# A change to a kernel

A Trainium2 kernel in raw Bass. Each change is traced through the code before it is run; then its result is given, and at the end why.

## The inputs

From the reference program:

~~~python
kernel_name = 'mk_seq_postln_d1_jaxref_r4_6ea101'
~~~

The reference program's inputs, by name, type and shape:

~~~text
L0_attn_u: float32 [1, 4096, 512]
L0_attn_W_in: float32 [512, 2320]
L0_attn_conv_w: float32 [4, 1280]
L0_attn_conv_b: float32 [1280]
L0_attn_dt_bias: float32 [16]
L0_attn_A_log: float32 [16]
L0_attn_D: float32 [16]
L0_attn_norm_scale: float32 [1024]
L0_attn_W_out: float32 [1024, 512]
L0_ffn_W_up: float32 [2048, 512]
L0_ffn_b_up: float32 [2048]
L0_ffn_W_down: float32 [256, 2048]
L0_ffn_b_down: float32 [256]
L0_ffn_W_q: float32 [1024, 256]
L0_ffn_keys: float32 [8, 64, 2, 64]
L0_ffn_down_embed: float32 [4096, 256]
L0_ffn_up_embed: float32 [4096, 512]
~~~

## The kernel

This version passes the check below. Parts that the changes do not touch are left out, as marked.

~~~python
from contextlib import ExitStack
import numpy as np
import concourse.bass as bass
from concourse import mybir
F32 = mybir.dt.float32
U32 = mybir.dt.uint32
ALU = mybir.AluOpType
ACT = mybir.ActivationFunctionType
AX = mybir.AxisListType
P = 128
T = 4096
D = 512
DI = 1024
NS = 128
NH = 16
HD = 64
TAPS = 4
CONV = DI + 2 * NS
DPROJ = 2 * DI + 2 * NS + NH
DC = 2048
DP = 256
EH = 8
TOP = 8
NK = 64
HALF = 64
NE = NK * NK
ROW = DP + D
NT = T // P
KD = D // P
KC = CONV // P
KX = DI // P
PARTS = 3
KU = DC // P
DMA_SCRATCH = 8192
KP = DP // P
RING = 13
PICKS = EH * TOP
NG = 2 * EH
DTB = 8
EPS = 1e-5
BANK = 512
DIAGS = 4
GROUPS = ("DD", "PPPD", "DD", "DDD", "PPD", "DDD", "DD", "DDD", "PDDD", "DDD", "DDD", "DDDD", "PDD", "PPPD", "PP", "PDD", "PPPP", "D", "DDD", "PPPD", "D", "PDD")
NEW = 4
LAG = 2
NGRP = len(GROUPS)
FIRST = [sum(len(x) for x in GROUPS[:g]) for g in range(NGRP + 1)]
KINDS = "".join(GROUPS)
PE_ROWS = [k for k in range(PICKS) if KINDS[k] == "P"]
DVE_ROWS = [k for k in range(PICKS) if KINDS[k] == "D"]
PE_GRPS = [g for g in range(NGRP) if "P" in GROUPS[g]]
NPG = len(PE_GRPS)
assert FIRST[NGRP] == PICKS and FIRST[NEW] < RING
def signal_of(k):
    return PE_GRPS.index(max(g for g in PE_GRPS if FIRST[g] <= k)) + 1
def rows_of(g, kind):
    return [k for k in range(FIRST[g], FIRST[g + 1]) if KINDS[k] == kind]
def build(nc, uT, u, W_in, W_out, W_upT, W_downT, W_q, keysT, embed, consts, iota8, conv_w, conv_b,
          dt_bias, A_log, D_cols, norm_cols, b_up, b_down, out):
    with ExitStack() as ctx:
        def sb(name, shape, dt=F32):
            return ctx.enter_context(nc.sbuf_tensor(name, shape, dt))
        def sem(name):
            return ctx.enter_context(nc.semaphore(name))
        w_in = sb("w_in", [P, KD, DPROJ])
        w_out = sb("w_out", [P, KX, D])
        w_up = sb("w_up", [P, KD, DC])
        w_down = sb("w_down", [P, KU, DP])
        w_key = sb("w_key", [P, KP, NG * NK])
        cst = sb("cst", [P, 4, P])
        ident, later, upto, ones = (cst[:, n, :] for n in range(4))
        xskip = sb("xskip", [P, KX, P])
        iota = sb("iota", [P, TOP])
        taps = sb("taps", [P, KC, TAPS])
        cbias = sb("cbias", [P, KC])
        dcol = sb("dcol", [P, KX])
        ncol = sb("ncol", [P, KX])
        bup = sb("bup", [P, KU])
        bdown = sb("bdown", [P, DP])
        small = sb("small", [P, 3, NH])
        steps = sb("steps", [P, NT, NH])
        epsc = sb("epsc", [P, 1])
        ring = sb("ring", [P, RING, ROW])
        ut = sb("ut", [P, D])
        h = sb("h", [P, DP])
        raw = sb("raw", [P, KC, TAPS - 1 + P])
# ... lines 87 to 104 left out
        pk = place[:, 0, :, :]
        idx = sb("idx", [P, 2, PICKS], U32)
        prob = sb("prob", [P, EH, TOP])
        psm = sb("psm", [P, 2, EH])
        hcur = sb("hcur", [P, DP])
        acc = sb("acc", [P, 2, D])
        zp = sb("zp", [P, PICKS])
        raised = sb("raised", [P, EH, TOP])
        coef = sb("coef", [P, PICKS])
        diag_c = sb("diag_c", [P, DIAGS, P])
        st6b = sb("st6b", [P, 6])
        mvb = sb("mvb", [P, 2])
        smb = sb("smb", [P, 2])
        uT_v = ut[:, :].rearrange("p (k c) -> p k c", k=KD)
        prob_v = prob[:, :, :].rearrange("p n k -> p (n k)")
        ixy = v1[:, :, :].rearrange("p (b n) k -> p b (n k)", b=2)
        btok, cbm = bcb[:, 0, :], bcb[:, 1, :]
        y = xdt
        yT = xdec
        h1T = seg
        u_tok = zs[:, D:DI]
        x1T = zs[:, 0:D].rearrange("p (k c) -> p k c", k=KD)
        hT = zs[:, D + DP:DI].rearrange("p (k c) -> p k c", k=KP)
        allsc = xdt[:, 0:BANK].rearrange("p (n c) -> p n c", n=EH)
        hot = xdt[:, :].rearrange("p (g k a) -> p g k a", g=NG, a=TOP)
        x1_new = xdt[:, 0:D]
        total, obuf = acc[:, 0, :], acc[:, 1, :]
        bank = [ctx.enter_context(nc.psum_tensor(f"bank{n}", [P, BANK], F32)) for n in range(8)]
        Z_BANKS, SEG_BANKS, XT_BANKS, MISC, YOFF_BANKS = (0, 2), (4, 1, 0, 2), (4, 1), 0, (2, 0)
        Y_BANKS, ST_BANKS, YT_BANKS, OP, XBC_BANKS = (6, 7), (4, 1), (2, 0), 6, (7, 2, 0)
        X1T, UP_BANKS, DOWN, HT, SIM_BANKS, SUM = 6, (4, 1, 7, 2), 6, 6, (7, 6), 5
        running = bank[3]
        XR_BANKS = (4, 1, 4)
        stage = ring[:, :, :].rearrange("p a b -> p (a b)")
        WQ_END = NG * DP + NG * NK
        wq_stage = stage[0:HALF, 0:NG * DP].rearrange("p (g c) -> p g c", g=NG)
        key_stage = stage[0:HALF, NG * DP:WQ_END].rearrange("p (g c) -> p g c", g=NG)
        u_stage = [stage[:, a:a + DTB * D].rearrange("p (t k c) -> p t k c", t=DTB, k=KD) for a in (WQ_END, 0)]
        KEY_BANKS, dt_banks = (0, 1, 2, 4), (3, 5)
        dt_stage = [acc[:, 1, :], x1[:, :]]
        soft_buf = {0: [acc[:, 0, n * P:(n + 1) * P] for n in range(3)],
                    1: [acc[:, 0, 0:3 * P], acc[:, 1, 0:3 * P], diag_c[:, 0:3, :].rearrange("p a b -> p (a b)")]}
        soft_tiles = {0: slice(0, DTB), 1: slice(DTB, NT)}
        w_small, wdt_in, wz_in = sem("w_small"), sem("wdt_in"), sem("wz_in")
        w_in_in, w_out_in, w_up_in, w_down_in, wq_in = (
            sem(n) for n in ("w_in_in", "w_out_in", "w_up_in", "w_down_in", "wq_in"))
        ublk_in, ut_in, utok_in = [sem("ublk_in0"), sem("ublk_in1")], sem("ut_in"), sem("utok_in")
        row_in = [sem(f"row_in{n}") for n in range(RING)]
        out_done = sem("out_done")
        zeroed, const_made, expa_made = sem("zeroed"), sem("const_made"), sem("expa_made")
        keyw_mm, keyw_out = sem("keyw_mm"), sem("keyw_out")
        dt_mm, dt_copied, dt_turned, dt_raw, dt_act, dt_dve = (
            sem(n) for n in ("dt_mm", "dt_copied", "dt_turned", "dt_raw", "dt_act", "dt_dve"))
        xbc_mm, z_mm, seg_mm, xT_mm, cb_mm, yoff_mm, y_mm, st_mm = (
            sem(n) for n in ("xbc_mm", "z_mm", "seg_mm", "xT_mm", "cb_mm", "yoff_mm", "y_mm", "st_mm"))
        yT_mm, op_mm, x1T_mm, h1_mm, hp_mm, hT_mm, sim_mm, row_pe = (
            sem(n) for n in ("yT_mm", "op_mm", "x1T_mm", "h1_mm", "hp_mm", "hT_mm", "sim_mm", "row_pe"))
        hist_ok, raw_ok, tap_ok, xc_ok, z_ok, am_ok, e_ok, dec_ok = (
            sem(n) for n in ("hist_ok", "raw_ok", "tap_ok", "xc_ok", "z_ok", "am_ok", "e_ok", "dec_ok"))
        xr_mm, xr_ok, skip_ok = sem("xr_mm"), sem("xr_ok"), sem("skip_ok")
        h1_copied, h1_turned = sem("h1_copied"), sem("h1_turned")
        yT_ok, sq_ok, rms_ok, ln_ok, x1T_ok, h1_ok, hT_ok, exp_ok, hcur_ok, coef_ok, diag_ok, ln2_ok, saved_ok = (
            sem(n) for n in ("yT_ok", "sq_ok", "rms_ok", "ln_ok", "x1T_ok", "h1_ok", "hT_ok", "exp_ok", "hcur_ok",
                             "coef_ok", "diag_ok", "ln2_ok", "saved_ok"))
        cur_ok, conv_ok, cbm_ok, xdt_ok, g_ok, xdec_ok, yoff_ok, y_half, y_ok, dcy_ok, st_ok, rr_ok, bn_ok, x1_ok, h_ok = (
            sem(n) for n in ("cur_ok", "conv_ok", "cbm_ok", "xdt_ok", "g_ok", "xdec_ok", "yoff_ok", "y_half", "y_ok",
                             "dcy_ok", "st_ok", "rr_ok", "bn_ok", "x1_ok", "h_ok"))
        top1_ok, found_ok, pair_ok, top2_ok, pick_ok, ixy_ok, idx_ok, soft_ok, dot_ok, row_used, sum_ok, r2_ok, o_ok = (
            sem(n) for n in ("top1_ok", "found_ok", "pair_ok", "top2_ok", "pick_ok", "ixy_ok", "idx_ok", "soft_ok", "dot_ok",
                             "row_used", "sum_ok", "r2_ok", "o_ok"))
        block = ctx.enter_context(nc.Block())
        @block.sync
        def _(sp):
            def load_u_block(b):
                sp.dma_start(u_stage[b % 2], uT[b * DTB:(b + 1) * DTB].rearrange("t p (k c) -> p t k c", k=KD))\
                    .then_inc(ublk_in[b % 2], 16)
            sp.dma_start(wq_stage, W_q.rearrange("(g n) c -> n g c", n=HALF)).then_inc(wq_in, 16)
            sp.dma_start(key_stage, keysT).then_inc(wq_in, 16)
            load_u_block(0)
            sp.dma_start(ut[:, :], uT[0]).then_inc(ut_in, 16)
            sp.wait_ge(keyw_mm, 4)
            sp.wait_ge(dt_mm, 2)
            load_u_block(1)
            for b in range(2, NT // DTB):
                sp.wait_ge(dt_mm, 2 * b - 2)
                load_u_block(b)
            sp.wait_ge(y_ok, 2)
            sp.dma_start(u_tok, u[0]).then_inc(utok_in, 16)
            def load_ut(i):
                sp.wait_ge(z_mm, 2 * i)
                sp.dma_start(ut[:, :], uT[bass.ds(i, 1)].rearrange("t p c -> p (t c)")).then_inc(ut_in, 16)
            def load_u(i):
                sp.wait_ge(y_ok, 2 * i + 2)
                sp.dma_start(u_tok, u[bass.ds(i, 1)].rearrange("t p c -> p (t c)")).then_inc(utok_in, 16)
            def store(t):
                sp.wait_ge(o_ok, t + 1)
                sp.dma_start(out[bass.ds(t, 1)].rearrange("t p c -> p (t c)"), obuf).then_inc(out_done, 16)
            load_ut(1)
            load_u(1)
            load_ut(2)
            for i in range(2, NT - 1):
                load_u(i)
                load_ut(i + 1)
                store(i - 2)
            load_u(NT - 1)
            store(NT - 3)
            store(NT - 2)
            store(NT - 1)
            sp.wait_ge(out_done, 16 * NT + 16)
        @block.gpsimd
        def _(pool):
            pool.memset(epsc[:, :], EPS).then_inc(zeroed, 1)
            pool.memset(smb[:, :], 0.0).then_inc(out_done, 16)
            pool.memset(state[:, :], 0.0).then_inc(zeroed, 1)
            pool.memset(raw[:, :, 0:TAPS - 1], 0.0).then_inc(zeroed, 1)
            def gathers(t, half, first):
                pool.wait_ge(idx_ok, t + 1)
                for k in range(PICKS):
                    j, of = (k - RING, t) if k >= RING else (max(range(k, PICKS, RING)), t - 1)
                    if k >= RING or not first:
                        if j in PE_ROWS:
                            pool.wait_ge(row_pe, NPG * of + signal_of(j))
                        else:
                            pool.wait_ge(row_used, len(DVE_ROWS) * of + DVE_ROWS.index(j) + 1)
                    pool.indirect_dma_start(
                        out=ring[:, k % RING, :], out_offset=None, in_=embed,
                        in_offset=bass.IndirectOffsetOnAxis(ap=idx[:, half, k:k + 1], axis=0))\
                        .then_inc(row_in[k % RING], 16)
            gathers(0, 0, True)
            for j in range(0, (NT - 2) // 2):
                gathers(2 * j + 1, 1, False)
                gathers(2 * j + 2, 0, False)
            gathers(NT - 1, 1, False)
        @block.tensor
        def _(pe):
# ... lines 240 to 271 left out
            pe.wait_ge(w_in_in, 16)
            def xbc_proj(i, first, part):
                if part == 0:
                    pe.wait_ge(ut_in, 16 * i + 16)
                if part == 2:
                    pe.wait_ge(xr_ok, 3 * i + 1)
                elif not first:
                    pe.wait_ge(st_ok, 2 * i - 1 + part)
                lo, hi = part * BANK, min(part * BANK + BANK, CONV)
                for k in range(KD):
                    m = pe.matmul(bank[XR_BANKS[part]][:, 0:hi - lo], uT_v[:, k, :], w_in[:, k, DI + lo:DI + hi],
                                  start=(k == 0), stop=(k == KD - 1))
                m.then_inc(xr_mm, 1)
            def turn_xbc(i, first, part):
                pe.wait_ge(xr_ok, 3 * i + part + 1)
                if not first:
                    if part == 0:
                        pe.wait_ge(y_ok, 2 * i)
                    else:
                        pe.wait_ge(yT_ok, 2 * i)
                for c in range(4 * part, min(4 * part + 4, KC)):
                    m = pe.transpose(bank[XBC_BANKS[part]][:, (c % 4) * P:(c % 4 + 1) * P], seg[:, c, :], ident)
                m.then_inc(xbc_mm, 1)
            def z_proj(i, b):
                if b == 0:
                    pe.wait_ge(tap_ok, PARTS * (i + 1))
                for k in range(KD):
                    m = pe.matmul(bank[Z_BANKS[b]][:, :], uT_v[:, k, :], w_in[:, k, b * BANK:(b + 1) * BANK],
                                  start=(k == 0), stop=(k == KD - 1))
                m.then_inc(z_mm, 1)
            def step_sums(i, b):
                if b >= 2:
                    pe.wait_ge(z_ok, 2 * i + b - 1)
                pe.wait_ge(am_ok, 4 * i + b + 1)
                pe.matmul(bank[SEG_BANKS[b]][:, :], later, seg[:, 4 * b:4 * b + 4, :],
                          start=True, stop=True).then_inc(seg_mm, 1)
# ... lines 308 to 352 left out
            def state_in(i):
                pe.wait_ge(dec_ok, 4 * i + 4)
                for b in range(2):
                    pe.wait_ge(xdec_ok, 2 * i + b + 1)
                    pe.matmul(bank[ST_BANKS[b]][:, :], btok, xdec[:, b * BANK:(b + 1) * BANK],
                              start=True, stop=True).then_inc(st_mm, 1)
            def turn_y(i):
                pe.wait_ge(y_ok, 2 * i + 2)
                for c in range(KX):
                    m = pe.transpose(bank[YT_BANKS[c // 4]][:, (c % 4) * P:(c % 4 + 1) * P], y[:, c * P:(c + 1) * P],
                                     ident)
                    if c % 4 == 3:
                        m.then_inc(yT_mm, 1)
            def out_proj(i, first, b):
                if first and b == 0:
                    pe.wait_ge(const_made, KX)
                pe.wait_ge(yT_ok, 2 * i + b + 1)
                for c in range(4 * b, 4 * b + 4):
                    m = pe.matmul(bank[OP][:, :], yT[:, c * P:(c + 1) * P], w_out[:, c, :],
                                  start=(c == 0), stop=(c == KX - 1))
                if b == 1:
                    m.then_inc(op_mm, 1)
            def turn_x1(i):
                pe.wait_ge(x1_ok, i + 1)
                for k in range(KD):
                    m = pe.transpose(bank[X1T][:, k * P:(k + 1) * P], x1_new[:, k * P:(k + 1) * P], ident)
                m.then_inc(x1T_mm, 1)
            def up_proj(i, b, first, ahead):
                if b == 0:
                    if first:
                        pe.wait_ge(w_up_in, 16)
                    pe.wait_ge(x1T_ok, i + 1)
                if b < 2:
                    pe.wait_ge(st_ok, 2 * i + b + 1)
                elif ahead:
                    pe.wait_ge(tap_ok, PARTS * (i + 1) + b - 1)
                for k in range(KD):
                    m = pe.matmul(bank[UP_BANKS[b]][:, :], x1T[:, k, :], w_up[:, k, b * BANK:(b + 1) * BANK],
                                  start=(k == 0), stop=(k == KD - 1))
                m.then_inc(h1_mm, 1)
            def turn_up(i, b):
                pe.wait_ge(h1_copied, 4 * i + b + 1)
                for c in range(4):
                    m = pe.transpose(bank[UP_BANKS[b]][:, c * P:(c + 1) * P], h1[:, b % 2, c * P:(c + 1) * P], ident)
                m.then_inc(h1_turned, 1)
            def down_proj(i, b, first, ahead):
                if b == 0:
                    if first:
                        pe.wait_ge(w_down_in, 16)
                pe.wait_ge(h1_ok, 4 * i + b + 1)
                for c in range(4 * b, 4 * b + 4):
                    m = pe.matmul(bank[DOWN][:, 0:DP], h1T[:, c, :], w_down[:, c, :],
                                  start=(c == 0), stop=(c == KU - 1))
                if b == 3:
                    m.then_inc(hp_mm, 1)
            def turn_h(i, ahead):
                pe.wait_ge(h_ok, i + 1)
                for c in range(KP):
                    m = pe.transpose(bank[HT][:, c * P:(c + 1) * P], h[:, c * P:(c + 1) * P], ident)
                m.then_inc(hT_mm, 1)
            def key_scores(i, b):
                if b == 0:
                    pe.wait_ge(hT_ok, i + 1)
                for c in range(KP):
                    m = pe.matmul(bank[SIM_BANKS[b]][:, :], hT[:, c, :], w_key[:, c, b * BANK:(b + 1) * BANK],
                                  start=(c == 0), stop=(c == KP - 1))
                m.then_inc(sim_mm, 1)
            def weighted(t, g, first):
                for k in rows_of(g, "P"):
                    n = PE_ROWS.index(k)
                    pe.wait_ge(diag_ok, len(PE_ROWS) * t + n + 1)
                    if n == 0 and not first:
                        pe.wait_ge(sum_ok, 3 * t - 2)
                    m = pe.matmul(bank[SUM][:, :], diag_c[:, (len(PE_ROWS) * t + n) % DIAGS, :], ring[:, k % RING, DP:ROW],
                                  start=(n == 0), stop=(n == len(PE_ROWS) - 1))
                if rows_of(g, "P"):
                    m.then_inc(row_pe, 1)
            def tile(i, first, ahead):
                def old(*which):
                    for g in which:
                        if not first:
                            weighted(i - 1, g, False)
                def new(*which):
                    for g in which:
                        weighted(i, g, first)
                if ahead:
                    xbc_proj(i + 1, False, 0)
# ... lines 440 to 480 left out
                    y_diag(i + 1, False, 0)
                    y_diag(i + 1, False, 1)
                old(18, 19)
                if ahead:
                    state_in(i + 1)
                    turn_y(i + 1)
                old(20, 21)
                if ahead:
                    out_proj(i + 1, False, 0)
                new(0)
                if ahead:
                    out_proj(i + 1, False, 1)
                new(1, 2, 3)
            xbc_proj(0, True, 0)
            xbc_proj(0, True, 1)
            xbc_proj(0, True, 2)
            turn_xbc(0, True, 0)
            turn_xbc(0, True, 1)
            turn_xbc(0, True, 2)
# ... lines 500 to 515 left out
            out_proj(0, True, 1)
            dt_proj(3)
            turn_dt(3)
            tile(0, True, True)
            for i in range(1, NT - 1):
                tile(i, False, True)
            tile(NT - 1, False, False)
            for g in range(NEW, NGRP):
                weighted(NT - 1, g, False)
        @block.scalar
        def _(act):
            w_in_k = W_in.rearrange("(k p) n -> p k n", p=P)
            act.dma_start(w_in[:, :, DPROJ - NH:DPROJ], w_in_k[:, :, DPROJ - NH:DPROJ]).then_inc(wdt_in, 16)
            act.dma_start(small[:, 0, :], dt_bias).then_inc(w_small, 16)
            act.dma_start(small[:, 1, :], A_log).then_inc(w_small, 16)
            act.dma_start(cst[:, :, :], consts).then_inc(w_small, 16)
            act.dma_start(iota[:, :], iota8).then_inc(w_small, 16)
            act.dma_start(taps[:, :, :], conv_w).then_inc(w_small, 16)
            act.dma_start(cbias[:, :], conv_b).then_inc(w_small, 16)
# ... lines 535 to 540 left out
            def copy_dt(b):
                for half in range(2):
                    act.wait_ge(dt_mm, 2 * b + half + 1)
                    act.activation(dt_stage[half][0:NH, :], bank[dt_banks[half]][0:NH, :], ACT.Copy).then_inc(dt_copied, 1)
            def soft_parts(n):
                act.wait_ge(dt_raw, 1 if n == 0 else NT // DTB)
                act.activation(soft_buf[n][0].rearrange("p (t c) -> p t c", c=NH), steps[:, soft_tiles[n], :], ACT.Abs)\
                    .then_inc(dt_act, 1)
                act.wait_ge(dt_act, 2 * n + 1)
                act.activation(soft_buf[n][0], soft_buf[n][0], ACT.Exp, scale=-1.0).then_inc(dt_act, 1)
            copy_dt(0)
            act.dma_start(w_out[:, :, :], W_out.rearrange("(k p) n -> p k n", p=P)).then_inc(w_out_in, 16)
# ... lines 553 to 556 left out
            def coefs(t, g):
                if g == 0:
                    act.wait_ge(soft_ok, 4 * t + 4)
                act.wait_ge(dot_ok, NGRP * t + g + 1)
                for k in range(FIRST[g], FIRST[g + 1]):
                    m = act.activation(coef[:, k:k + 1], prob_v[:, k:k + 1], ACT.Silu, scale=zp[:, k:k + 1])
                m.then_inc(coef_ok, 1)
                mine = rows_of(g, "P")
                if mine:
                    act.wait_ge(coef_ok, NGRP * t + g + 1)
                for k in mine:
                    n = PE_ROWS.index(k)
                    if len(PE_ROWS) * t + n >= DIAGS:
                        act.wait_ge(row_pe, NPG * (t - (n < DIAGS)) + signal_of(PE_ROWS[n - DIAGS]))
                    act.activation(diag_c[:, (len(PE_ROWS) * t + n) % DIAGS, :], ident, ACT.Copy, scale=coef[:, k:k + 1]).then_inc(diag_ok, 1)
            def history(i):
                act.wait_ge(conv_ok, PARTS * 3 * i)
                act.activation(raw[:, :, 0:TAPS - 1], raw[:, :, P:P + TAPS - 1], ACT.Copy).then_inc(hist_ok, 1)
                act.wait_ge(hist_ok, i)
                act.wait_ge(y_mm, i)
            def xbc_copy(i, part):
                act.wait_ge(xr_mm, 3 * i + part + 1)
                n = min(4, KC - 4 * part)
                act.activation(seg[:, 4 * part:4 * part + n, :],
                               bank[XR_BANKS[part]][:, 0:n * P].rearrange("p (a c) -> p a c", a=n), ACT.Copy)\
                    .then_inc(xr_ok, 1)
            def inputs(i, b):
                n = min(4, KC - 4 * b)
                at = bank[XBC_BANKS[b]]
                act.wait_ge(xbc_mm, 3 * i + b + 1)
                act.activation(raw[:, 4 * b:4 * b + n, TAPS - 1:],
                               at[:, 0:n * P].rearrange("p (a c) -> p a c", a=n), ACT.Copy).then_inc(raw_ok, 1)
                for c in range(4 * b, 4 * b + n):
                    m = act.activation(xc[:, c, :], at[:, (c % 4) * P:(c % 4 + 1) * P], ACT.Identity,
                                       bias=cbias[:, c:c + 1], scale=taps[:, c, TAPS - 1:TAPS])
                m.then_inc(tap_ok, 1)
            def conv_silu(i):
                act.wait_ge(conv_ok, PARTS * 3 * (i + 1))
                act.activation(xc[:, :, :], xc[:, :, :], ACT.Silu).then_inc(xc_ok, 1)
            def skip_term(i):
                act.wait_ge(xc_ok, i + 1)
                for c in range(KX):
                    m = act.activation(xskip[:, c, :], xc[:, c, :], ACT.Copy, scale=dcol[:, c:c + 1])
                m.then_inc(skip_ok, 1)
            def masked_steps(i, which, first):
                act.wait_ge(cur_ok, 2 * i + 2)
                if not first:
                    act.wait_ge(hp_mm, i)
                for hh in which:
                    m = act.activation(seg[:, hh, :], upto, ACT.Copy, scale=cur[:, 1, hh:hh + 1])
                    if hh % 4 == 3:
                        m.then_inc(am_ok, 1)
            def gates(i, first):
                for b in range(2):
                    act.wait_ge(z_mm, 2 * i + b + 1)
                    if b == 0 and not first:
                        act.wait_ge(sim_mm, 2 * i)
                    act.activation(zs[:, b * BANK:(b + 1) * BANK], bank[Z_BANKS[b]][:, :], ACT.Silu).then_inc(z_ok, 1)
            def decays(i, first):
# ... lines 616 to 628 left out
            def end_decay(i, which):
                act.wait_ge(xdt_ok, 2 * i + 2)
                act.wait_ge(dec_ok, 4 * i + 3)
                for hh in which:
                    m = act.activation(xdec[:, hh * HD:(hh + 1) * HD], xdt[:, hh * HD:(hh + 1) * HD], ACT.Copy,
                                       scale=decay[:, 2, hh:hh + 1])
                m.then_inc(xdec_ok, 1)
            def state_decay(i, which):
                act.wait_ge(yoff_mm, i + 1)
                act.wait_ge(dec_ok, 4 * i + 2)
                for hh in which:
                    m = act.activation(state[:, hh * HD:(hh + 1) * HD], state[:, hh * HD:(hh + 1) * HD], ACT.Copy,
                                       scale=decay[:, 1, hh:hh + 1])
                m.then_inc(dcy_ok, 1)
            def turn_y(i):
                for b in range(2):
                    act.wait_ge(yT_mm, 2 * i + b + 1)
                    if b == 0:
                        act.wait_ge(st_mm, 2 * i + 2)
                    act.activation(yT[:, b * BANK:(b + 1) * BANK], bank[YT_BANKS[b]][:, :], ACT.Identity).then_inc(yT_ok, 1)
            def gated_squares(i):
                act.wait_ge(yT_mm, 2 * i + 2)
                act.activation(y[:, :], y[:, :], ACT.Square, accum_out=sm[:, 0:1]).then_inc(sq_ok, 1)
            def gated_rms(i):
                act.wait_ge(sq_ok, i + 1)
                act.activation(sm[:, 1:2], sm[:, 0:1], ACT.Sqrt, scale=1.0 / DI, bias=epsc[:, :]).then_inc(rms_ok, 1)
            def deviation(i):
                act.wait_ge(bn_ok, 4 * i + 3)
                act.activation(sm[:, 3:4], mv[:, 1:2], ACT.Sqrt, bias=epsc[:, :]).then_inc(ln_ok, 1)
            def turn_x1(i):
                act.wait_ge(x1T_mm, i + 1)
                act.activation(x1T, bank[X1T][:, :].rearrange("p (a c) -> p a c", a=KD), ACT.Copy).then_inc(x1T_ok, 1)
            def up_copy(i, b):
                act.wait_ge(h1_mm, 4 * i + b + 1)
                if 4 * i + b >= 2:
                    act.wait_ge(h1_turned, 4 * i + b - 1)
                act.activation(h1[:, b % 2, :], bank[UP_BANKS[b]][:, :], ACT.Copy).then_inc(h1_copied, 1)
            def up_silu(i, b):
                act.wait_ge(h1_turned, 4 * i + b + 1)
                for c in range(4 * b, 4 * b + 4):
                    m = act.activation(h1T[:, c, :], bank[UP_BANKS[b]][:, (c % 4) * P:(c % 4 + 1) * P], ACT.Silu,
                                       bias=bup[:, c:c + 1])
                m.then_inc(h1_ok, 1)
            def turn_h(i):
                act.wait_ge(hT_mm, i + 1)
                act.activation(hT, bank[HT][:, 0:DP].rearrange("p (a c) -> p a c", a=KP), ACT.Copy).then_inc(hT_ok, 1)
            def soft_exp(i):
                act.wait_ge(soft_ok, 4 * i + 1)
                act.activation(raised[:, :, :], raised[:, :, :], ACT.Exp).then_inc(exp_ok, 1)
            def back_sqrt(t):
                act.wait_ge(sum_ok, 3 * t + 3)
                act.activation(smb[:, 0:1], mvb[:, 1:2], ACT.Sqrt, bias=epsc[:, :]).then_inc(ln2_ok, 1)
            def hand_over(i, first):
                act.wait_ge(h_ok, i + 1)
                if not first:
                    act.wait_ge(dot_ok, NGRP * i)
                act.activation(hcur[:, :], h[:, :], ACT.Copy).then_inc(hcur_ok, 1)
            def save_x1(i, first):
                act.wait_ge(x1_ok, i + 1)
                if not first:
                    act.wait_ge(row_used, len(DVE_ROWS) * i - len(DVE_ROWS) + 1)
                act.activation(x1[:, :], x1_new, ACT.Copy).then_inc(saved_ok, 1)
            def tile(i, first, ahead):
                def old(*which):
                    for g in which:
                        if not first:
                            coefs(i - 1, g)
                def new(*which):
                    for g in which:
                        coefs(i, g)
                if ahead:
                    history(i + 1)
                old(4)
                if ahead:
                    xbc_copy(i + 1, 0)
                    xbc_copy(i + 1, 1)
                    xbc_copy(i + 1, 2)
                    inputs(i + 1, 0)
                old(5)
                if ahead:
                    inputs(i + 1, 1)
# ... lines 710 to 746 left out
                old(18, 19)
                if ahead:
                    end_decay(i + 1, range(NH // 2, NH))
                old(20, 21)
                hand_over(i, first)
                if ahead:
                    state_decay(i + 1, range(NH // 2))
                    state_decay(i + 1, range(NH // 2, NH))
                    turn_y(i + 1)
                new(0, 1)
                if ahead:
                    gated_squares(i + 1)
                    gated_rms(i + 1)
                new(2)
                if not first:
                    back_sqrt(i - 1)
                if ahead:
                    deviation(i + 1)
                new(3)
# ... lines 766 to 784 left out
            deviation(0)
            copy_dt(3)
            soft_parts(1)
            tile(0, True, True)
            for i in range(1, NT - 1):
                tile(i, False, True)
            tile(NT - 1, False, False)
            for g in range(NEW, NGRP):
                coefs(NT - 1, g)
            back_sqrt(NT - 1)
        @block.vector
        def _(dve):
            for c in range(2 * KP):
                dve.wait_ge(keyw_mm, c + 1)
                dve.tensor_copy(w_key[:, c // 2, (c % 2) * BANK:(c % 2 + 1) * BANK], bank[KEY_BANKS[c]][:, :])\
                    .then_inc(keyw_out, 1)
            dve.wait_ge(w_small, 160)
            def raw_dt(b):
                dve.wait_ge(dt_turned, b + 1)
                dve.tensor_tensor(steps[:, b * DTB:(b + 1) * DTB, :],
                                  bank[dt_banks[0]][:, 0:DTB * NH].rearrange("p (t n) -> p t n", n=NH),
                                  small[:, 0:1, :].to_broadcast([P, DTB, NH]), ALU.add).then_inc(dt_raw, 1)
            def softplus(n):
                e, p, r = soft_buf[n]
                x = steps[:, soft_tiles[n], :].rearrange("p a b -> p (a b)")
                at = 16 * n
                dve.wait_ge(dt_act, 2 * n + 2)
                dve.tensor_scalar(r, e, 2.0, None, ALU.add).then_inc(dt_dve, 1)
                dve.wait_ge(dt_dve, at + 1)
                dve.reciprocal(r, r).then_inc(dt_dve, 1)
# ... lines 815 to 825 left out
                dve.scalar_tensor_tensor(out=p, in0=p, scalar=1.0, in1=r, op0=ALU.add, op1=ALU.mult)\
                    .then_inc(dt_dve, 1)
                dve.tensor_scalar(x, x, 0.0, 0.5, ALU.max, ALU.mult).then_inc(dt_dve, 1)
                dve.wait_ge(dt_dve, at + 14)
                dve.tensor_tensor(p, p, x, ALU.add).then_inc(dt_dve, 1)
                dve.wait_ge(dt_dve, at + 15)
                dve.tensor_scalar(x, p, 2.0, None, ALU.mult).then_inc(dt_dve, 1)
# ... lines 833 to 837 left out
            def heads(ap):
                return ap.rearrange("p (n c) -> p n c", c=HD)
            def time_steps(i):
                dt_i = steps[:, bass.ds(i, 1), :]
                dve.tensor_scalar(cur[:, 0:1, :], dt_i, 1.0, None, ALU.mult).then_inc(cur_ok, 1)
                dve.scalar_tensor_tensor(out=cur[:, 1:2, :], in0=dt_i, scalar=-1.0, in1=small[:, 2:3, :],
                                         op0=ALU.mult, op1=ALU.mult).then_inc(cur_ok, 1)
            def convolve(i, j, part):
                if j == 0:
                    dve.wait_ge(tap_ok, PARTS * i + part + 1)
                else:
                    dve.wait_ge(conv_ok, PARTS * (3 * i + j - 1) + part + 1)
                for c in range(4 * part, min(4 * part + 4, KC)):
                    m = dve.scalar_tensor_tensor(out=xc[:, c, :], in0=raw[:, c, j:j + P], scalar=taps[:, c, j:j + 1],
                                                 in1=xc[:, c, :], op0=ALU.mult, op1=ALU.add)
                m.then_inc(conv_ok, 1)
            def scaled_x(i):
                for b in range(2):
                    dve.wait_ge(xT_mm, 2 * i + b + 1)
                    dve.tensor_tensor(heads(xdt[:, b * BANK:(b + 1) * BANK]), heads(bank[XT_BANKS[b]][:, :]),
                                      cur[:, 0, 8 * b:8 * b + 8].unsqueeze(2).to_broadcast([P, 8, HD]),
                                      ALU.mult).then_inc(xdt_ok, 1)
            def masked_products(i):
                dve.wait_ge(dec_ok, 4 * i + 4)
                dve.tensor_tensor(cbm, cbm, upto, ALU.mult).then_inc(cbm_ok, 1)
                dve.wait_ge(e_ok, 4 * i + 4)
                dve.wait_ge(cbm_ok, i + 1)
                dve.tensor_tensor(seg[:, :, :], seg[:, :, :], cbm.unsqueeze(1).to_broadcast([P, NH, P]),
                                  ALU.mult).then_inc(g_ok, 1)
# ... lines 867 to 874 left out
            def scan_add(i, b):
                half = slice(b * BANK, (b + 1) * BANK)
                dve.wait_ge(yoff_ok, 2 * i + b + 1)
                dve.tensor_tensor(y[:, half], y[:, half], bank[Y_BANKS[b]][:, :], ALU.add).then_inc(y_half, 1)
            def scan_gate(i, b):
                half = slice(b * BANK, (b + 1) * BANK)
                dve.wait_ge(z_ok, 2 * i + 2)
                dve.wait_ge(y_half, 2 * i + b + 1)
                dve.tensor_tensor(y[:, half], y[:, half], zs[:, half], ALU.mult).then_inc(y_ok, 1)
            def new_state(i):
                dve.wait_ge(dcy_ok, 2 * i + 2)
                for b in range(2):
                    dve.wait_ge(st_mm, 2 * i + b + 1)
                    dve.tensor_tensor(state[:, b * BANK:(b + 1) * BANK], state[:, b * BANK:(b + 1) * BANK],
                                      bank[ST_BANKS[b]][:, :], ALU.add).then_inc(st_ok, 1)
# ... lines 890 to 901 left out
            def norm1(i):
                dve.wait_ge(ln_ok, i + 1)
                dve.reciprocal(sm[:, 4:5], sm[:, 3:4]).then_inc(bn_ok, 1)
                dve.wait_ge(bn_ok, 4 * i + 4)
                dve.tensor_scalar(x1_new, x1_new, mv[:, 0:1], sm[:, 4:5], ALU.subtract, ALU.mult).then_inc(x1_ok, 1)
            def private(i, first):
                dve.wait_ge(hp_mm, i + 1)
                if not first:
                    dve.wait_ge(hcur_ok, i)
                dve.tensor_tensor(h[:, :], bank[DOWN][:, 0:DP], bdown[:, :], ALU.add).then_inc(h_ok, 1)
            def top_half(i, b):
                dve.wait_ge(sim_mm, 2 * i + b + 1)
                for g in range(8 * b, 8 * b + 8):
                    m = dve.max(out=v1[:, g, :], in_=bank[SIM_BANKS[b]][:, (g % 8) * NK:(g % 8 + 1) * NK])
                m.then_inc(top1_ok, 1)
            def find_half(i, b):
                dve.wait_ge(top1_ok, 2 * i + b + 1)
                for g in range(8 * b, 8 * b + 8):
                    m = dve.max_index(i1[:, g, :], v1[:, g, :], bank[SIM_BANKS[b]][:, (g % 8) * NK:(g % 8 + 1) * NK])
                m.then_inc(found_ok, 1)
            def pair_sums(i):
                dve.wait_ge(top1_ok, 2 * i + 2)
                dve.wait_ge(saved_ok, i + 1)
                dve.tensor_tensor(allsc.rearrange("p n (a b) -> p n a b", a=TOP),
                                  v1[:, 0:EH, :].unsqueeze(3).to_broadcast([P, EH, TOP, TOP]),
                                  v1[:, EH:NG, :].unsqueeze(2).to_broadcast([P, EH, TOP, TOP]), ALU.add).then_inc(pair_ok, 1)
            def top_pairs(i):
                dve.wait_ge(pair_ok, i + 1)
                for n in range(EH):
                    m = dve.max(out=v2[:, n, :], in_=allsc[:, n, :])
                m.then_inc(top2_ok, 1)
            def shifted(i):
                dve.wait_ge(top2_ok, 4 * i + 1)
                dve.tensor_tensor(raised[:, :, :], v2[:, :, :], v2[:, :, 0:1].to_broadcast([P, EH, TOP]), ALU.subtract)\
                    .then_inc(soft_ok, 1)
            def find_pairs(i):
                dve.wait_ge(top2_ok, 4 * i + 1)
                for n in range(EH):
                    m = dve.max_index(pk[:, n, :], v2[:, n, :], allsc[:, n, :])
                m.then_inc(top2_ok, 1)
            def places(i):
                dve.wait_ge(top2_ok, 4 * i + 2)
                dve.tensor_scalar(place[:, 1, :, :], pk[:, :, :], TOP - 1, None, ALU.bitwise_and).then_inc(top2_ok, 1)
                dve.wait_ge(top2_ok, 4 * i + 3)
                dve.tensor_scalar(pk[:, :, :], pk[:, :, :], 3, None, ALU.logical_shift_right).then_inc(top2_ok, 1)
# ... lines 947 to 953 left out
            def numbers(i):
                dve.wait_ge(pick_ok, TOP * (i + 1))
                dve.tensor_reduce(ixy[:, :, :], hot.rearrange("p (b n) k a -> p b (n k) a", b=2), AX.X, ALU.add).then_inc(ixy_ok, 1)
                dve.wait_ge(ixy_ok, i + 1)
                dve.scalar_tensor_tensor(out=idx[:, bass.ds(i % 2, 1), :], in0=ixy[:, 0:1, :], scalar=float(NK), in1=ixy[:, 1:2, :],
                                         op0=ALU.mult, op1=ALU.add).then_inc(idx_ok, 1)
            def softmax(i, first):
                dve.wait_ge(exp_ok, i + 1)
                dve.tensor_reduce(psm[:, 0, :], raised[:, :, :], AX.X, ALU.add).then_inc(soft_ok, 1)
                dve.wait_ge(soft_ok, 4 * i + 2)
                dve.reciprocal(psm[:, 1, :], psm[:, 0, :]).then_inc(soft_ok, 1)
                dve.wait_ge(soft_ok, 4 * i + 3)
                if not first:
                    dve.wait_ge(coef_ok, NGRP * i)
                dve.tensor_tensor(prob[:, :, :], raised[:, :, :], psm[:, 1, :].unsqueeze(2).to_broadcast([P, EH, TOP]),
                                  ALU.mult).then_inc(soft_ok, 1)
            def uses(k):
                return len(range(k % RING, PICKS, RING))
            def dot(t, k, last):
                dve.wait_ge(row_in[k % RING], 16 * (uses(k) * t + k // RING + 1))
                m = dve.scalar_tensor_tensor(out=ring[:, k % RING, 0:DP], in0=ring[:, k % RING, 0:DP], scalar=1.0,
                                             in1=hcur[:, :], op0=ALU.mult, op1=ALU.mult, accum_out=zp[:, k:k + 1])
                if last:
                    m.then_inc(dot_ok, 1)
            def weigh(t, k, first):
                n = DVE_ROWS.index(k)
                if n == 0:
                    dve.wait_ge(saved_ok, t + 1)
                if n > 0 or not first:
                    dve.wait_ge(row_used, len(DVE_ROWS) * t + n)
                if n == len(DVE_ROWS) - 1 and not first:
                    dve.wait_ge(o_ok, t)
                dve.scalar_tensor_tensor(out=total if n == len(DVE_ROWS) - 1 else running[:, :],
                                         in0=ring[:, k % RING, DP:ROW], scalar=coef[:, k:k + 1],
                                         in1=x1[:, :] if n == 0 else running[:, :],
                                         op0=ALU.mult, op1=ALU.add).then_inc(row_used, 1)
            def weigh_all(t, g, first):
                for n in range(g - LAG + 1, g + 1):
                    mine = rows_of(n, "D")
                    if mine:
                        dve.wait_ge(coef_ok, NGRP * t + n + 1)
                    for k in mine:
                        weigh(t, k, first)
            def group(t, g, first):
                mine = range(FIRST[g], FIRST[g + 1])
                late = rows_of(g - LAG, "D") if g >= LAG else []
                if g == 0:
                    dve.wait_ge(hcur_ok, t + 1)
                    dve.wait_ge(soft_ok, 4 * t + 4)
                for n in range(max(len(mine), len(late))):
                    if n < len(mine):
                        dot(t, mine[n], n == len(mine) - 1)
                    if n < len(late):
                        if n == 0:
                            dve.wait_ge(coef_ok, NGRP * t + g - LAG + 1)
                        weigh(t, late[n], first)
            def back_sum(t):
                dve.wait_ge(row_used, len(DVE_ROWS) * (t + 1))
                dve.wait_ge(row_pe, NPG * (t + 1))
                dve.tensor_tensor(total, total, bank[SUM][:, :], ALU.add).then_inc(sum_ok, 1)
                dve.wait_ge(sum_ok, 3 * t + 1)
                dve.bn_stats(st6b[:, :], total).then_inc(sum_ok, 1)
                dve.wait_ge(sum_ok, 3 * t + 2)
                dve.bn_aggr(mvb[:, :], st6b[:, :]).then_inc(sum_ok, 1)
            def back_norm(t):
                dve.wait_ge(ln2_ok, t + 1)
                dve.reciprocal(smb[:, 1:2], smb[:, 0:1]).then_inc(r2_ok, 1)
                dve.wait_ge(r2_ok, t + 1)
                dve.wait_ge(out_done, 16 * t + 16)
# ... lines 1023 to 1025 left out
                def old(*which):
                    for g in which:
                        if not first:
                            group(i - 1, g, False)
                def new(*which):
                    for g in which:
                        group(i, g, first)
# ... lines 1033 to 1125 left out
def kernel(L0_attn_u, L0_attn_W_in, L0_attn_conv_w, L0_attn_conv_b, L0_attn_dt_bias, L0_attn_A_log, L0_attn_D,
# ... lines 1127 to 1130 left out
    def a(x):
        return np.asarray(x)
    def c(x):
        return np.ascontiguousarray(x)
    def rows(x):
        return c(np.broadcast_to(a(x)[None, :], (P, x.shape[0])))
    def cols(x, n):
        return c(a(x).reshape(n, P).T)
# ... lines 1139 to 1164 left out
    args = [nc.dram_tensor(n, x.shape, mybir.dt.from_np(x.dtype), kind="ExternalInput").ap() for n, x in arrays.items()]
    args.append(nc.dram_tensor("out", (NT, P, D), F32, kind="ExternalOutput").ap())
# ... lines 1167 to 1170 left out
~~~

## The check

Each version is built for the chip and then run in the instruction-level simulator with its race detector on. The run must end, and the outputs must be finite and agree with the reference within bounds. A version can fail by a data race, a semaphore race, a deadlock, NaN or inf, wrong values, a read of memory that it has not written, or a refusal by the build. The simulator fills memory that was never written with NaN and refuses most reads of bytes that still belong to an earlier tile.

## Change 1, to the kernel above

~~~diff
--- before.py
+++ after.py
@@ -39,7 +39,7 @@
 DTB = 8
 EPS = 1e-5
 BANK = 512
-DIAGS = 4
+BUFS = 4
 GROUPS = ("DD", "PPPD", "DD", "DDD", "PPD", "DDD", "DD", "DDD", "PDDD", "DDD", "DDD", "DDDD", "PDD", "PPPD", "PP", "PDD", "PPPP", "D", "DDD", "PPPD", "D", "PDD")
 NEW = 4
 LAG = 2
@@ -48,11 +48,8 @@
 KINDS = "".join(GROUPS)
 PE_ROWS = [k for k in range(PICKS) if KINDS[k] == "P"]
 DVE_ROWS = [k for k in range(PICKS) if KINDS[k] == "D"]
-PE_GRPS = [g for g in range(NGRP) if "P" in GROUPS[g]]
-NPG = len(PE_GRPS)
+NPR = len(PE_ROWS)
 assert FIRST[NGRP] == PICKS and FIRST[NEW] < RING
-def signal_of(k):
-    return PE_GRPS.index(max(g for g in PE_GRPS if FIRST[g] <= k)) + 1
 def rows_of(g, kind):
     return [k for k in range(FIRST[g], FIRST[g + 1]) if KINDS[k] == kind]
 def build(nc, uT, u, W_in, W_out, W_upT, W_downT, W_q, keysT, embed, consts, iota8, conv_w, conv_b,
@@ -69,7 +66,6 @@
         w_key = sb("w_key", [P, KP, NG * NK])
         cst = sb("cst", [P, 4, P])
         ident, later, upto, ones = (cst[:, n, :] for n in range(4))
-        xskip = sb("xskip", [P, KX, P])
         iota = sb("iota", [P, TOP])
         taps = sb("taps", [P, KC, TAPS])
         cbias = sb("cbias", [P, KC])
@@ -111,7 +107,8 @@
         zp = sb("zp", [P, PICKS])
         raised = sb("raised", [P, EH, TOP])
         coef = sb("coef", [P, PICKS])
-        diag_c = sb("diag_c", [P, DIAGS, P])
+        scaled = sb("scaled", [P, BUFS, D])
+        turned = sb("turned", [P, D])
         st6b = sb("st6b", [P, 6])
         mvb = sb("mvb", [P, 2])
         smb = sb("smb", [P, 2])
@@ -119,6 +116,7 @@
         prob_v = prob[:, :, :].rearrange("p n k -> p (n k)")
         ixy = v1[:, :, :].rearrange("p (b n) k -> p b (n k)", b=2)
         btok, cbm = bcb[:, 0, :], bcb[:, 1, :]
+        xskip = raw[:, 0:KX, TAPS - 1:]
         y = xdt
         yT = xdec
         h1T = seg
@@ -132,7 +130,7 @@
         bank = [ctx.enter_context(nc.psum_tensor(f"bank{n}", [P, BANK], F32)) for n in range(8)]
         Z_BANKS, SEG_BANKS, XT_BANKS, MISC, YOFF_BANKS = (0, 2), (4, 1, 0, 2), (4, 1), 0, (2, 0)
         Y_BANKS, ST_BANKS, YT_BANKS, OP, XBC_BANKS = (6, 7), (4, 1), (2, 0), 6, (7, 2, 0)
-        X1T, UP_BANKS, DOWN, HT, SIM_BANKS, SUM = 6, (4, 1, 7, 2), 6, 6, (7, 6), 5
+        X1T, UP_BANKS, DOWN, HT, SIM_BANKS, SUM, BACK = 6, (4, 1, 7, 2), 6, 6, (7, 6), 5, 2
         running = bank[3]
         XR_BANKS = (4, 1, 4)
         stage = ring[:, :, :].rearrange("p a b -> p (a b)")
@@ -143,7 +141,7 @@
         KEY_BANKS, dt_banks = (0, 1, 2, 4), (3, 5)
         dt_stage = [acc[:, 1, :], x1[:, :]]
         soft_buf = {0: [acc[:, 0, n * P:(n + 1) * P] for n in range(3)],
-                    1: [acc[:, 0, 0:3 * P], acc[:, 1, 0:3 * P], diag_c[:, 0:3, :].rearrange("p a b -> p (a b)")]}
+                    1: [acc[:, 0, 0:3 * P], acc[:, 1, 0:3 * P], scaled[:, 0, 0:3 * P]]}
         soft_tiles = {0: slice(0, DTB), 1: slice(DTB, NT)}
         w_small, wdt_in, wz_in = sem("w_small"), sem("wdt_in"), sem("wz_in")
         w_in_in, w_out_in, w_up_in, w_down_in, wq_in = (
@@ -157,15 +155,15 @@
             sem(n) for n in ("dt_mm", "dt_copied", "dt_turned", "dt_raw", "dt_act", "dt_dve"))
         xbc_mm, z_mm, seg_mm, xT_mm, cb_mm, yoff_mm, y_mm, st_mm = (
             sem(n) for n in ("xbc_mm", "z_mm", "seg_mm", "xT_mm", "cb_mm", "yoff_mm", "y_mm", "st_mm"))
-        yT_mm, op_mm, x1T_mm, h1_mm, hp_mm, hT_mm, sim_mm, row_pe = (
-            sem(n) for n in ("yT_mm", "op_mm", "x1T_mm", "h1_mm", "hp_mm", "hT_mm", "sim_mm", "row_pe"))
+        yT_mm, op_mm, x1T_mm, h1_mm, hp_mm, hT_mm, sim_mm, row_pe, back_mm = (
+            sem(n) for n in ("yT_mm", "op_mm", "x1T_mm", "h1_mm", "hp_mm", "hT_mm", "sim_mm", "row_pe", "back_mm"))
         hist_ok, raw_ok, tap_ok, xc_ok, z_ok, am_ok, e_ok, dec_ok = (
             sem(n) for n in ("hist_ok", "raw_ok", "tap_ok", "xc_ok", "z_ok", "am_ok", "e_ok", "dec_ok"))
         xr_mm, xr_ok, skip_ok = sem("xr_mm"), sem("xr_ok"), sem("skip_ok")
         h1_copied, h1_turned = sem("h1_copied"), sem("h1_turned")
-        yT_ok, sq_ok, rms_ok, ln_ok, x1T_ok, h1_ok, hT_ok, exp_ok, hcur_ok, coef_ok, diag_ok, ln2_ok, saved_ok = (
+        yT_ok, sq_ok, rms_ok, ln_ok, x1T_ok, h1_ok, hT_ok, exp_ok, hcur_ok, coef_ok, scaled_ok, turned_ok, ln2_ok, saved_ok = (
             sem(n) for n in ("yT_ok", "sq_ok", "rms_ok", "ln_ok", "x1T_ok", "h1_ok", "hT_ok", "exp_ok", "hcur_ok",
-                             "coef_ok", "diag_ok", "ln2_ok", "saved_ok"))
+                             "coef_ok", "scaled_ok", "turned_ok", "ln2_ok", "saved_ok"))
         cur_ok, conv_ok, cbm_ok, xdt_ok, g_ok, xdec_ok, yoff_ok, y_half, y_ok, dcy_ok, st_ok, rr_ok, bn_ok, x1_ok, h_ok = (
             sem(n) for n in ("cur_ok", "conv_ok", "cbm_ok", "xdt_ok", "g_ok", "xdec_ok", "yoff_ok", "y_half", "y_ok",
                              "dcy_ok", "st_ok", "rr_ok", "bn_ok", "x1_ok", "h_ok"))
@@ -223,7 +221,7 @@
                     j, of = (k - RING, t) if k >= RING else (max(range(k, PICKS, RING)), t - 1)
                     if k >= RING or not first:
                         if j in PE_ROWS:
-                            pool.wait_ge(row_pe, NPG * of + signal_of(j))
+                            pool.wait_ge(scaled_ok, NPR * of + PE_ROWS.index(j) + 1)
                         else:
                             pool.wait_ge(row_used, len(DVE_ROWS) * of + DVE_ROWS.index(j) + 1)
                     pool.indirect_dma_start(
@@ -289,6 +287,8 @@
                         pe.wait_ge(y_ok, 2 * i)
                     else:
                         pe.wait_ge(yT_ok, 2 * i)
+                    if XBC_BANKS[part] == BACK and i > 1:
+                        pe.wait_ge(sum_ok, 3 * i - 5)
                 for c in range(4 * part, min(4 * part + 4, KC)):
                     m = pe.transpose(bank[XBC_BANKS[part]][:, (c % 4) * P:(c % 4 + 1) * P], seg[:, c, :], ident)
                 m.then_inc(xbc_mm, 1)
@@ -420,13 +420,19 @@
             def weighted(t, g, first):
                 for k in rows_of(g, "P"):
                     n = PE_ROWS.index(k)
-                    pe.wait_ge(diag_ok, len(PE_ROWS) * t + n + 1)
+                    pe.wait_ge(scaled_ok, NPR * t + n + 1)
                     if n == 0 and not first:
-                        pe.wait_ge(sum_ok, 3 * t - 2)
-                    m = pe.matmul(bank[SUM][:, :], diag_c[:, (len(PE_ROWS) * t + n) % DIAGS, :], ring[:, k % RING, DP:ROW],
-                                  start=(n == 0), stop=(n == len(PE_ROWS) - 1))
-                if rows_of(g, "P"):
+                        pe.wait_ge(turned_ok, t)
+                    for c in range(KD):
+                        m = pe.matmul(bank[SUM][:, c * P:(c + 1) * P], scaled[:, (NPR * t + n) % BUFS, c * P:(c + 1) * P],
+                                      ident, start=(n == 0 and c == 0), stop=(n == NPR - 1 and c == KD - 1),
+                                      is_transpose=True, skip_group_check=True)
                     m.then_inc(row_pe, 1)
+            def turn_back(t):
+                pe.wait_ge(turned_ok, t + 1)
+                for c in range(KD):
+                    m = pe.transpose(bank[BACK][:, c * P:(c + 1) * P], turned[:, c * P:(c + 1) * P], ident)
+                m.then_inc(back_mm, 1)
             def tile(i, first, ahead):
                 def old(*which):
                     for g in which:
@@ -487,6 +493,8 @@
                 old(20, 21)
                 if ahead:
                     out_proj(i + 1, False, 0)
+                if not first:
+                    turn_back(i - 1)
                 new(0)
                 if ahead:
                     out_proj(i + 1, False, 1)
@@ -522,6 +530,7 @@
             tile(NT - 1, False, False)
             for g in range(NEW, NGRP):
                 weighted(NT - 1, g, False)
+            turn_back(NT - 1)
         @block.scalar
         def _(act):
             w_in_k = W_in.rearrange("(k p) n -> p k n", p=P)
@@ -565,16 +574,19 @@
                 if mine:
                     act.wait_ge(coef_ok, NGRP * t + g + 1)
                 for k in mine:
-                    n = PE_ROWS.index(k)
-                    if len(PE_ROWS) * t + n >= DIAGS:
-                        act.wait_ge(row_pe, NPG * (t - (n < DIAGS)) + signal_of(PE_ROWS[n - DIAGS]))
-                    act.activation(diag_c[:, (len(PE_ROWS) * t + n) % DIAGS, :], ident, ACT.Copy, scale=coef[:, k:k + 1]).then_inc(diag_ok, 1)
-            def history(i):
-                act.wait_ge(conv_ok, PARTS * 3 * i)
-                act.activation(raw[:, :, 0:TAPS - 1], raw[:, :, P:P + TAPS - 1], ACT.Copy).then_inc(hist_ok, 1)
-                act.wait_ge(hist_ok, i)
-                act.wait_ge(y_mm, i)
+                    n = NPR * t + PE_ROWS.index(k)
+                    if n >= BUFS:
+                        act.wait_ge(row_pe, n - BUFS + 1)
+                    act.activation(scaled[:, n % BUFS, :], ring[:, k % RING, DP:ROW], ACT.Copy, scale=coef[:, k:k + 1])\
+                        .then_inc(scaled_ok, 1)
+            def sum_out(t):
+                act.wait_ge(row_pe, NPR * (t + 1))
+                if t > 0:
+                    act.wait_ge(back_mm, t)
+                act.activation(turned[:, :], bank[SUM][:, :], ACT.Copy).then_inc(turned_ok, 1)
             def xbc_copy(i, part):
+                if part == 0 and i > 0:
+                    act.wait_ge(y_mm, i)
                 act.wait_ge(xr_mm, 3 * i + part + 1)
                 n = min(4, KC - 4 * part)
                 act.activation(seg[:, 4 * part:4 * part + n, :],
@@ -583,6 +595,9 @@
             def inputs(i, b):
                 n = min(4, KC - 4 * b)
                 at = bank[XBC_BANKS[b]]
+                if b == 0 and i > 0:
+                    act.wait_ge(hist_ok, i)
+                    act.wait_ge(y_mm, i)
                 act.wait_ge(xbc_mm, 3 * i + b + 1)
                 act.activation(raw[:, 4 * b:4 * b + n, TAPS - 1:],
                                at[:, 0:n * P].rearrange("p (a c) -> p a c", a=n), ACT.Copy).then_inc(raw_ok, 1)
@@ -593,6 +608,7 @@
             def conv_silu(i):
                 act.wait_ge(conv_ok, PARTS * 3 * (i + 1))
                 act.activation(xc[:, :, :], xc[:, :, :], ACT.Silu).then_inc(xc_ok, 1)
+                act.activation(raw[:, :, 0:TAPS - 1], raw[:, :, P:P + TAPS - 1], ACT.Copy).then_inc(hist_ok, 1)
             def skip_term(i):
                 act.wait_ge(xc_ok, i + 1)
                 for c in range(KX):
@@ -696,8 +712,6 @@
                 def new(*which):
                     for g in which:
                         coefs(i, g)
-                if ahead:
-                    history(i + 1)
                 old(4)
                 if ahead:
                     xbc_copy(i + 1, 0)
@@ -753,6 +767,8 @@
                     state_decay(i + 1, range(NH // 2))
                     state_decay(i + 1, range(NH // 2, NH))
                     turn_y(i + 1)
+                if not first:
+                    sum_out(i - 1)
                 new(0, 1)
                 if ahead:
                     gated_squares(i + 1)
@@ -791,6 +807,7 @@
             tile(NT - 1, False, False)
             for g in range(NEW, NGRP):
                 coefs(NT - 1, g)
+            sum_out(NT - 1)
             back_sqrt(NT - 1)
         @block.vector
         def _(dve):
@@ -1009,8 +1026,8 @@
                         weigh(t, late[n], first)
             def back_sum(t):
                 dve.wait_ge(row_used, len(DVE_ROWS) * (t + 1))
-                dve.wait_ge(row_pe, NPG * (t + 1))
-                dve.tensor_tensor(total, total, bank[SUM][:, :], ALU.add).then_inc(sum_ok, 1)
+                dve.wait_ge(back_mm, t + 1)
+                dve.tensor_tensor(total, total, bank[BACK][:, :], ALU.add).then_inc(sum_ok, 1)
                 dve.wait_ge(sum_ok, 3 * t + 1)
                 dve.bn_stats(st6b[:, :], total).then_inc(sum_ok, 1)
                 dve.wait_ge(sum_ok, 3 * t + 2)
~~~

### Trace

1. The diff, hunk by hunk.
- `DIAGS` becomes `BUFS = 4`; `PE_GRPS`, `NPG` and `signal_of` go; `NPR = len(PE_ROWS)` comes.
- `xskip` loses its buffer and becomes `raw[:, 0:KX, TAPS - 1:]`; `diag_c` gives way to `scaled` [P, 4, 512] and `turned` [P, 512]; `soft_buf[1][2]` moves to `scaled[:, 0, 0:384]`.
- `BACK = 2` names PSUM bank 2. Semaphores `back_mm`, `scaled_ok` and `turned_ok` come, `diag_ok` goes.
- `gathers` waits `scaled_ok` for P rows. `turn_xbc` gains a wait on `sum_ok`.
- `weighted` transposes scaled rows into bank 5, with `row_pe` per row; `turn_back` transposes `turned` into bank 2 and is placed near the end of the tile and after the loop.
- `coefs` scales ring rows; `history` goes; `sum_out` comes; `xbc_copy`, `inputs` and `conv_silu` take over history's waits and copy.
- `back_sum` reads bank 2 behind `back_mm`.

2. Space and operands. Per partition, xskip frees 8*128*4 = 4096 bytes and diag_c 4*128*4 = 2048; scaled adds 4*512*4 = 8192 and turned 2048. Growth is 4096 bytes; the total cannot be formed because declarations are left out. The new operands are fp32, with TensorE and ScalarE writing PSUM and SBUF respectively. `turned` is written by `sum_out` before `turn_back` reads it, through `turned_ok` t+1.

3. Does the transpose accumulate correctly? For n = 0, c = 0, `start` is true and clears the bits of bank 5; c = 1..3 write other columns with clear bits and overwrite. For n = 1 the bits are set and fp32 values add. The Trainium skill's PSUM page limits the never-accumulates statement to 1- and 2-byte transposes, and says an fp32 transpose sets its bits. `scaled` chunk as stationary operand and `ident` as moving give chunk.T, and `turn_back` turns the sum back. The arithmetic holds.

4. Slots of `scaled`. Global row n uses slot n % 4. ACT waits `row_pe` n - 3 from n = 4, which marks row n-4 as consumed, since `row_pe` now rises once per row. PE waits `scaled_ok` n+1. The gather that replaces P row j waits `scaled_ok` NPR*of + index + 1, raised after ACT has read the row; DVE's in-place dot on that row precedes through `dot_ok` and `coef_ok`. Closed by `act.wait_ge(dot_ok, NGRP * t + g + 1)`.

5. Bank 5 reuse. `sum_out(t)` waits `row_pe` NPR*(t+1), the last row of tile t, and copies bank 5. The first row of tile t+1 waits `turned_ok` t+1. ACT issues `sum_out(i-1)` before `new(0, 1)`, PE issues `old(20, 21)` before that. No crossing there.

6. `soft_buf[1]` in slot 0 of `scaled`: softplus(1) uses it on DVE before the groups of tile 0. The first ACT write to slot 0 sits in `coefs(0, 1)`, behind `dot_ok` 2, which DVE raises later in its queue. The middle of softplus is left out, but its position is unchanged.

7. `raw` now carries history and xskip. `conv_silu(i)` waits `conv_ok` 9*(i+1), so convolutions have read `raw`; then columns 128..130 are copied to 0..2 and `hist_ok` becomes i+1. `skip_term(i)` waits only `xc_ok` i+1 and then overwrites `raw[:, c, 3:131]`, whose last three columns the history copy reads. Could that write overtake the read? Both are on ScalarE, and the skill's TensorE page states ScalarE is strict FIFO; the pair is a later write behind an earlier read on that engine. It is a possible weak spot, not a shown race. `inputs(i, 0)` waits `hist_ok` i and `y_mm` i; `xskip`'s readers lie in left-out PE lines.

8. Bank 2 before `turn_back`. In tile i the previous writer is `turn_y(i+1)` with YT_BANKS[0] = 2, read by ACT, which raises `yT_ok`. `out_proj(i+1, False, 0)` waits `yT_ok` 2(i+1)+1 before `turn_back(i-1)` is issued. That side is ordered. `back_sum(i-1)` then reads bank 2 behind `back_mm` i.

9. Bank 2 after `turn_back`. The new guard is
`if XBC_BANKS[part] == BACK and i > 1: pe.wait_ge(sum_ok, 3 * i - 5)`,
active for part 1. Which tile's sum does 3*i - 5 name? `back_sum(t)` raises `sum_ok` to 3t+1, 3t+2, 3t+3. Solving 3t+1 = 3i-5 gives t = i-2. For i = 2 the target is 1, the first increment of `back_sum(0)`.

10. When is `turn_xbc(2, False, 1)` issued? Its call in `tile` is left out, but printed lines fix the side it must lie on. ACT's tile(1) runs `inputs(2, 1)`, waiting `xbc_mm` 3*2+1+1 = 8. Tiles 0 and 1 give 6; parts 0 and 1 of tile 2 must supply the rest. Only after that does ACT reach `sum_out(0)`, near the end of its tile(1).

11. Following the sum: `back_sum(0)` needs `back_mm` 1. That comes only from `turn_back(0)`, which needs `turned_ok` 1 from `sum_out(0)`, which sits behind `inputs(2, 1)` in ACT's queue. So `sum_ok` 1 depends on `xbc_mm` 8, and `xbc_mm` 8 depends on the PE instruction waiting for `sum_ok` 1. In PE's queue, too, `turn_back(0)` comes after `turn_y(2)`, which needs `y_ok` 6 and therefore the convolved inputs of tile 2.

12. Could the constant match some earlier sum? The last `turn_back` issued before `turn_xbc(i)` is in tile i-2, for t = i-3, whose first increment is 3(i-3)+1 = 3i-8. The guard asks for three more, one whole tile later. Could another line raise `sum_ok`? Its three printed increments are in `back_sum`, and the chain `sum_ok` 3t+1, 3t+2 plus `back_sqrt`'s 3t+3 fits exactly three per tile. No spare increment exists.

13. First trips: turn_xbc(0) has `first` true and no guard; turn_xbc(1, False, 1) fails `i > 1`. Tile(0) can proceed. In tile(1) PE stops at `sum_ok` 1, ACT at `xbc_mm` 8, and DVE cannot finish `back_sum(0)` because `back_mm` stays 0.

14. Remaining places. The last tile issues `turn_back(NT-2)` after `down_proj` has waited on `h1_ok`, and the trailing `turn_back(NT-1)` waits `turned_ok` NT; `sum_out(NT-1)` waits `back_mm` NT-1. These counts are consistent but are not reached.

15. Weighing: step 7 is only a possible issue on one in-order engine. The cycle of steps 9 to 11 holds on every schedule, in tile(1): PE's wait on `sum_ok` 1 precedes everything that can raise it. The forecast is a deadlock.

Verdict before the run: it deadlocks (chance of passing: 4 in 100).

### Result

The version deadlocked.

~~~text
DeadlockException: Deadlock detected!
simulate(): machine quiescent with 36 timeline(s) still parked — deadlock:
  core 0 I-18914: parked on SemWait { wait: SyncWait { sync_type: semaphore, id: 137, ant_name: Some("xbc_mm"), wait_mode: sem_ge_imm, wait_value: Some(8), wait_reg: None }, receive_overhead_ns: 8 }
  core 0 I-29228: parked on SemWait { wait: SyncWait { sync_type: semaphore, id: 156, ant_name: Some("tap_ok"), wait_mode: sem_ge_imm, wait_value: Some(8), wait_reg: None }, receive_overhead_ns: 7 }
[cut]
~~~

## Trying a fix

Steps 9 to 12 found it: for i = 2 the added guard asks `sum_ok` 1. `xbc_mm` 8 is `inputs(2, 1)`; `tap_ok` 8 is likely `convolve(2, 0, 1)`. The cut message omits `sum_ok`. The guard must name `back_sum(i - 3)`: `3 * i - 8`, from i = 3.

~~~diff
--- before.py
+++ after.py
@@ -288,6 +288,6 @@
                     else:
                         pe.wait_ge(yT_ok, 2 * i)
-                    if XBC_BANKS[part] == BACK and i > 1:
-                        pe.wait_ge(sum_ok, 3 * i - 5)
+                    if XBC_BANKS[part] == BACK and i > 2:
+                        pe.wait_ge(sum_ok, 3 * i - 8)
                 for c in range(4 * part, min(4 * part + 4, KC)):
                     m = pe.transpose(bank[XBC_BANKS[part]][:, (c % 4) * P:(c % 4 + 1) * P], seg[:, c, :], ident)
~~~

For i = 3 the guard asks `sum_ok` 1, from `back_sum(0)`. ScalarE passes `back_sqrt(i - 3)`, which waits for that whole sum, before `xbc_copy(i, part)`, so the new count cannot close a cycle. The last tile's `up_proj` into bank 2 stands behind `back_sqrt(NT - 3)` through `deviation` and `x1T_ok`. No space or increment changes. The remaining risk is a hidden fault in `xskip` sharing `raw`, or in the left-out reader lines; passing is likely. Chance of passing: 85 in 100.

The patched version passed the check.

The run confirms that `i > 2` with `3 * i - 8` removes the deadlock and that the check finds no further fault; the patched version was not run on a chip. It cures the fault, giving up no part of the change. `turn_xbc(i, False, 1)` also waits for `xr_ok` 3i+2, which ScalarE raises after `back_sqrt(i - 3)`, so printed lines already order that read. The reading of `tap_ok` 8 remains a guess at left-out calls.

## Why change 1 failed

The rule comes from the code: an in-order queue must not wait on a sum that its own later instruction feeds. Before the change `back_sum` read bank 5, and `weighted` guarded it with `sum_ok` `3 * t - 2`; bank 2 held no back sum. A chip would hang too (not run); the Trainium skill's hang page lists unsatisfiable semaphore waits as a cause.

The trace in hindsight. The forecast was right, and steps 9 to 11 decided it. Step 10 placed the left-out call through the printed `inputs(2, 1)`; step 14's order of `down_proj` and `turn_back(NT-2)` rested on left-out lines. Step 3's fp32 adding, inferred from the bits, fits the patched version in the simulator only. Step 7's question about the history copy and `skip_term` is not touched by the repair; the simulator reported no race there.

To carry over. When a change to a software-pipelined kernel adds a wait for a shared buffer, such as a PSUM bank, solve the wait value for the tile it names, and check that each instruction of the waiting engine on which that tile's increment depends, directly or through other engines, stands earlier in that engine's queue than the wait.
